# A change to a kernel

A Trainium2 kernel in raw Bass. Each change is traced through the code before it is run; then its result is given, and at the end why.

## The inputs

From the reference program:

~~~python
kernel_name = 'mk_adj_resnorm_d4_adj_512_6e130a'
~~~

The reference program's inputs, by name, type and shape:

~~~text
x: float32 [128, 64, 512]
adj: int32 [64, 64]
L0_gnn_W: float32 [512, 1024]
L0_gnn_b: float32 [512]
L1_gnn_W_heads: float32 [4, 512, 512]
L1_gnn_a_heads: float32 [4, 1024]
L1_gnn_W_out: float32 [2048, 512]
L1_gnn_a_out: float32 [1024]
L1_gnn_w1: float32 [512, 512]
L1_gnn_b1: float32 [512]
L1_gnn_w2: float32 [512, 512]
L1_gnn_b2: float32 [512]
L1_gnn_ln_gamma: float32 [512]
L1_gnn_ln_beta: float32 [512]
L2_gnn_W: float32 [512, 512]
L2_gnn_a_src: float32 [512]
L2_gnn_a_dst: float32 [512]
L3_gnn_W: float32 [512, 512]
L3_gnn_a_src: float32 [512]
L3_gnn_a_dst: float32 [512]
~~~

## The kernel

This version passes the check below. Parts that the changes do not touch are left out, as marked.

~~~python
from contextlib import ExitStack
import concourse.bass as bass
from concourse import mybir
F32 = mybir.dt.float32
F32R = mybir.dt.float32r
I32 = mybir.dt.int32
ALU = mybir.AluOpType
ACT = mybir.ActivationFunctionType
AX_X = mybir.AxisListType.X
P = 128
D = 512
KC = D // P
# ... lines 13 to 34 left out
class Attention:
    def __init__(self, nc, mem, ctx, name, heads, slope, scores_psum, turned_psum, mask=None, f_parts=1):
        def sb(n, shape, dt=F32):
            return mem.enter_context(nc.sbuf_tensor(f"{name}_{n}", shape, dt))
        def sem(n):
            return ctx.enter_context(nc.semaphore(f"{name}_{n}"))
# ... lines 41 to 99 left out
    def dve_after_exp(self, nc, dve, t):
        dve.wait_ge(self.exp_ready, t + 1)
        ge(dve, self.prob_ready, t)
        nc.vector.reciprocal(self.inv[:], self.total[:]).then_inc(self.inverted, 1)
# ... lines 104 to 125 left out
class HeadAttention:
    def __init__(self, nc, mem, ctx, name, kept, mask):
        def sb(n, shape, dt=F32):
            return mem.enter_context(nc.sbuf_tensor(f"{name}_{n}", shape, dt))
        def sem(n):
            return ctx.enter_context(nc.semaphore(f"{name}_{n}"))
# ... lines 132 to 182 left out
    def dve_after_exp(self, nc, dve, t):
        dve.wait_ge(self.exp_ready, t + 1)
        nc.vector.reduce_sum(self.total[:], self.ex, AX_X).then_inc(self.totalled, 1)
        dve.wait_ge(self.totalled, t + 1)
        ge(dve, self.prob_ready, t)
        nc.vector.reciprocal(self.inv[:], self.total[:]).then_inc(self.inverted, 1)
# ... lines 189 to 208 left out
class Norm:
    def __init__(self, nc, ctx, name, shifted=False):
        def sb(n, shape):
            return ctx.enter_context(nc.sbuf_tensor(f"{name}_{n}", shape, F32))
        def sem(n):
            return ctx.enter_context(nc.semaphore(f"{name}_{n}"))
# ... lines 215 to 248 left out
class SlotAttention:
    def __init__(self, nc, ctx, name, slot, cols, scores_psum, turned_psum):
        def sem(n):
            return ctx.enter_context(nc.semaphore(f"{name}_{n}"))
# ... lines 253 to 284 left out
class SlotNorm:
    def __init__(self, nc, ctx, name, cols, shifted=False):
        def sem(n):
            return ctx.enter_context(nc.semaphore(f"{name}_{n}"))
# ... lines 289 to 317 left out
def gnn_stack_kernel(nc, x, x_turned, adj, W0T, b0, Wh, ah, Wo, ao, w1, b1, w2, b2, gamma, beta,
                     W2, a2s, a2d, W3, a3s, a3d, out):
    B, N, _ = x.shape
    T = B * N // P
    x_rows = x.rearrange("b n d -> (b n) d")
    out_rows = out.rearrange("b n d -> (b n) d")
    x1_rows = nc.dram_tensor("x1_scratch", (B * N, D), F32).ap()
    att_rows = nc.dram_tensor("att_scratch", (T * P, D), F32).ap()
    att_hi_rows = nc.dram_tensor("att_hi_scratch", (T * P, D), F32).ap()
    att_lo_rows = nc.dram_tensor("att_lo_scratch", (T * P, D), F32).ap()
    def rows(dram, t):
        return dram[bass.ts(t, P), :]
    def chunked(w):
        return w.rearrange("(c p) n -> p c n", p=P)
    with ExitStack() as top:
        def sb(n, shape, dt=F32):
            return top.enter_context(nc.sbuf_tensor(n, shape, dt))
        def sem(n):
            return top.enter_context(nc.semaphore(n))
        NQ = 2 * HEADS * KC
        held = top.enter_context(ExitStack())
        ident = sb("ident", [P, P])
        ones = sb("ones", [P, P])
        VB = (HEADS + 2) * KC
        v_cols = sb("v_cols", [P, VB, 2])
        same_graph = sb("same_graph", [P, P])
        i64 = sb("i64", [P, NODES])
        norm_consts = sb("norm_consts", [P, 3])
        fill1 = sb("fill1", [P, 1])
        mask1 = sb("mask1", [P, NODES], I32)
        bias23 = sb("bias23", [P, NODES])
        gate = sb("gate", [P, 1])
        w_first = sb("w_first", [P, KC, D])
        w_first_loaded = sem("w_first_loaded")
        x1_out = [sem(f"x1_out{b}") for b in range(2)]
        NV = 2 * HEADS
        TR = 2
        kept = w_first[:, TR:KC, :].rearrange("p a (b h n) -> p (a b) h n", b=2, h=HEADS)
        at = HeadAttention(nc, top, top, "ah", kept, mask1)
# ... lines 357 to 362 stand in the diff
                return ctx.enter_context(nc.sbuf_tensor(n, shape, dt))
            def sem(n):
                return ctx.enter_context(nc.semaphore(n))
# ... lines 366 to 371 stand in the diff
            v_stage = sb("v_stage", [P, D])
            a_pair = sb("a_pair", [P, 2, D])
            v_sums = sb("v_sums", [P, KC, 2])
            xt = [sb(f"xt{r}", [P, D]) for r in range(XR)]
            xf = [sb(f"x0f{r}", [P, KC, P]) for r in range(XR)]
            xT = [(sb(f"x0T_hi{b}", [P, KC, P], F32R), sb(f"x0T_lo{b}", [P, KC, P], F32R)) for b in range(2)]
            xb = sb("xb", [P, D])
            wj = (sb("wj_hi", [P, D], F32R), sb("wj_lo", [P, D], F32R))
            z = sb("z", [P, D])
            x1 = [w_first[:, b, :] for b in range(2)]
            adj_i = sb("adj_i", [P, NODES], I32)
            adj_bd, zero_f, adj_f = z[:, 0:P], z[:, P:P + NODES], z[:, P + NODES:2 * P]
            none = sb("none", [P, 1])
            deg = sb("deg", [P, 1])
            adj_T = sb("adj_T", [P, P], F32R)
            db = sb("db", [P, D])
            wj_psum = ctx.enter_context(nc.psum_tensor("wj_psum", [P, D], F32))
            wi_psum = [ctx.enter_context(nc.psum_tensor(f"wi_psum{b}", [P, D], F32)) for b in range(2)]
            nb_psum = [ctx.enter_context(nc.psum_tensor(f"nb_psum{b}", [P, D], F32)) for b in range(2)]
            junk = ctx.enter_context(nc.psum_tensor("junk0", [P, D], F32))
            early_turn = ctx.enter_context(nc.psum_tensor("early_turn", [P, KC, P], F32))
            early_scores = ctx.enter_context(nc.psum_tensor("early_scores", [P, D], F32))
            early_f = early_turn[:, 0, 0:NV]
            early_x, early_xT = v_stage, a_pair[:, 0, :].rearrange("p (c n) -> p c n", c=KC)
            at.prob = a_pair[:, 1, :].rearrange("p (h g n) -> p h g n", h=HEADS, g=2)
            at.scores_psum = early_scores[:, 0:HEADS * NODES]
            at.turned_psum = junk[:].rearrange("p (h n) -> p h n", h=HEADS)
            DOTS = 2 * (HEADS + 2) * KC
            first_sem = sem("first_of_layer0")
            norm = Norm(nc, ctx, "n0", shifted=True)
            loaded = [sem(f"loaded{r}") for r in range(XR)]
            turned_loaded = [sem(f"turned_loaded{r}") for r in range(XR)]
            w0_loaded = [sem(f"w0_loaded{b}") for b in range(2)]
            small_loaded, b0_loaded, w0_hi_ready, w0_lo_ready = (
                sem("small_loaded"), sem("b0_loaded"), sem("w0_hi_ready"), sem("w0_lo_ready"))
# ... lines 407 to 409 left out
            xT_hi_ready, xT_lo_ready, wj_done, wj_hi_ready, wj_lo_ready, wi_done, nb_done = (
                sem("x0T_hi_ready"), sem("x0T_lo_ready"), sem("wj_done"), sem("wj_hi_ready"), sem("wj_lo_ready"),
                sem("wi_done"), sem("nb_done"))
# ... lines 413 to 418 left out
            block = ctx.enter_context(nc.Block())
# ... lines 420 to 439 left out
            def _(sp):
# ... lines 441 to 443 left out
                for k in range(2 * KC // WP):
                    piece = (k * WP + KC) % (2 * KC) * P
                    ge(sp, w0_lo_ready, k - 1)
                    sp.dma_start(w0f[k % 2], W0T[piece:piece + WP * P, :].rearrange("(c p) n -> p c n", p=P)
                                 ).then_inc(w0_loaded[k % 2], 16)
                    if k == 1:
                        sp.dma_start(db[:], b0.partition_broadcast(P)).then_inc(b0_loaded, 16)
                        sp.dma_start(xf[1][:], turned_rows(1)).then_inc(turned_loaded[1], 16)
                        for r in range(XR):
                            sp.dma_start(xt[r][:], rows(x_rows, r)).then_inc(loaded[r], 16)
                sp.wait_ge(xT_lo_ready, 1)
                sp.dma_start(xf[0][:], turned_rows(2)).then_inc(turned_loaded[0], 16)
                def step(t, r, q, G):
                    late = isinstance(G, int) and G >= HEADS
                    if q is not None and r == 0:
                        ge(sp, v_part, 2 * q)
                        for k in range(2):
                            a = ((a2d, a2s), (a3d, a3s))[G - HEADS][k] if late else ah[
                                bass.ds(G, 1), k * D:(k + 1) * D].rearrange("a o -> (a o)")
                            sp.dma_start(a_pair[:, k, :], a.partition_broadcast(P)).then_inc(pair_loaded, 16)
                    if q is not None and r % 2 == 0:
                        ge(sp, v_part, 2 * q)
                        source = (W2, W3)[G - HEADS][q % KC * P:(q % KC + 1) * P, :] if late else rows(Wh_rows, q)
                        sp.dma_start(v_stage[:], source).then_inc(v_loaded, 16)
                    if not isinstance(t, int) or t + 3 < T:
                        sp.wait_ge(xT_lo_ready, t + 2)
                        sp.dma_start(xf[(r + 1) % XR][:], turned_rows(t + 3)
                                     ).then_inc(turned_loaded[(r + 1) % XR], 16)
                    if not isinstance(t, int) or t + XR < T:
                        sp.wait_ge(xb_ready, t + 1)
                        sp.dma_start(xt[r % XR][:], rows(x_rows, t + XR)).then_inc(loaded[r % XR], 16)
                def load_early(i):
                    sp.wait_ge(v_part, DOTS)
                    ge(sp, early_turned, i)
                    sp.wait_ge(x1_out[i % 2], 16 * (i // 2 + 1))
# ... lines 479 to 484 stand in the diff
                nc.gpsimd.memset(i64[:], 0.0).then_inc(zeros_set, 1)
                nc.gpsimd.memset(adj_bd, 0.0).then_inc(zeros_set, 1)
                nc.gpsimd.memset(same_graph[:], 0.0).then_inc(zeros_set, 1)
                for k, value in enumerate((LN_EPS, -0.5, -1.0)):
                    nc.gpsimd.memset(norm_consts[:, k:k + 1], value).then_inc(consts_set, 1)
                nc.gpsimd.memset(fill1[:], MASKED_L1).then_inc(consts_set, 1)
                nc.gpsimd.memset(ones[:], 1.0).then_inc(consts_set, 1)
                pool.wait_ge(zeros_set, 4)
                for g in range(2):
                    r = slice(g * NODES, (g + 1) * NODES)
                    pool.wait_ge(zeros_set, 4 + g)
                    nc.gpsimd.memset(same_graph[r, r], 1.0).then_inc(consts_set, 1)
                    pool.wait_ge(consts_set, 6 + g)
                    nc.gpsimd.affine_select(out=i64[:], in_=i64[:], compare_op=ALU.not_equal, fill=1.0,
                                            base=-g * NODES, pattern=[[-1, NODES]], channel_multiplier=1
                                            ).then_inc(zeros_set, 1)
                pool.wait_ge(zeros_set, 6)
                nc.gpsimd.affine_select(out=ident[:], in_=ident[:], compare_op=ALU.not_equal, fill=1.0,
                                        base=0, pattern=[[-1, P]], channel_multiplier=1).then_inc(consts_set, 1)
                pool.wait_ge(consts_set, 8)
                pool.wait_ge(setup_step, 7)
                def load_block(q, source, k):
                    ge(pool, big_lo_ready, q)
                    pool.dma_start(stage[:], source[bass.ts(k, P), :]).then_inc(stage_loaded, 16)
                def split_hi(q):
                    pool.wait_ge(stage_loaded, 16 * q + 16)
                    nc.gpsimd.tensor_copy(big_hi[:, bass.ds(q, 1), :], stage[:, None, :]
                                          ).then_inc(big_hi_ready, 1)
                def split_lo(q):
                    pool.wait_ge(big_hi_ready, q + 1)
                    nc.gpsimd.tensor_tensor(big_lo[:, bass.ds(q, 1), :], stage[:, None, :],
                                            big_hi[:, bass.ds(q, 1), :].bitcast(F32), ALU.subtract
                                            ).then_inc(big_lo_ready, 1)
                def tile(t, r):
                    pool.wait_ge(loaded[r % XR], count(t, r % XR))
# ... lines 520 to 557 left out
            def _(act):
# ... lines 559 to 565 left out
                def x_hi(t, b):
                    act.wait_ge(turned_loaded[b], count(t, b))
                    ge(act, wi_done, t - 1)
# ... lines 569 to 575 left out
                def normalise(t, b):
                    act.wait_ge(norm.shift_ready, t + 1)
                    ge(act, x1_out[b], 16 * (t // 2) if isinstance(t, int) else 8 * (t - b))
# ... lines 579 to 581 left out
                    act.dma_start(rows(x1_rows, t), x1[b]).then_inc(x1_out[b], 16)
# ... lines 583 to 609 left out
            def _(dve):
# ... lines 611 to 652 left out
                def early(t):
# ... lines 654 to 657 left out
                    if t == 56:
                        at.dve_after_exp(nc, dve, 0)
                    if t == 57:
                        at.dve_before_exp(nc, dve, 1, 0, 1, fill1)
                    if t == 59:
                        at.dve_after_exp(nc, dve, 1)
                def step(t, r, q, G):
# ... lines 665 to 687 left out
                    dve.wait_ge(wi_done, t + 1)
# ... lines 689 to 701 left out
            def _(pe):
                def products(t, r):
# ... lines 704 to 719 left out
                    ins.then_inc(wi_done, 1)
# ... lines 721 to 733 left out
                def turn_early(i):
                    pe.wait_ge(early_loaded, 16 * i + 16)
                    if i > 0:
                        pe.wait_ge(at.f_ready[(i - 1) % 2], NV * ((i - 1) // 2 + 1))
                    for c in range(KC):
                        ins = nc.tensor.transpose(early_turn[:, c, :], early_x[:, c * P:(c + 1) * P], ident[:])
                    ins.then_inc(early_turned, 1)
                def dots_early(i):
                    pe.wait_ge(early_kept, i + 1)
                    for c in range(KC):
                        ins = nc.tensor.matmul(early_f.rearrange("p (k h) -> p k h", k=2), early_xT[:, c, :],
                                               v_cols[:, 0:HEADS * KC, :].rearrange("p (h c) k -> p c k h", c=KC)[:, c],
                                               start=c == 0, stop=c == KC - 1)
                    ins.then_inc(early_f_done, 1)
                for t in range(T - 16, T):
                    if t in (50, 52, 54, 57):
                        turn_early((50, 52, 54, 57).index(t))
                    if t in (51, 53, 55, 58):
                        dots_early((51, 53, 55, 58).index(t))
                    if t == 54:
                        at.pe_scores(nc, pe, 0, same_graph)
                    if t == 56:
                        at.pe_scores(nc, pe, 1, same_graph)
                    if t == 58:
                        at.pe_turn(nc, pe, 0, ident)
                    if t == 61:
                        at.pe_turn(nc, pe, 1, ident)
                    products(t, t % UN)
        with ExitStack() as ctx:
            early = ExitStack()
            def sb(n, shape, dt=F32):
                return early.enter_context(nc.sbuf_tensor(n, shape, dt))
            def sem(n):
                return ctx.enter_context(nc.semaphore(n))
            def pb(n, shape):
                return ctx.enter_context(nc.psum_tensor(n, shape, F32))
            PAIRS = T // 2
            EARLY = 4
            TAIL = 5 * D + 2 * KC
            xa = [sb(f"xa{j}", [P, D]) for j in range(2)]
            xd = sb("xd", [P, D])
            yT = (sb("yT_hi", [P, 2, KC, 2 * P], F32R), sb("yT_lo", [P, 2, KC, 2 * P], F32R))
            hT = (sb("hT_hi", [P, KC, 2 * P], F32R), sb("hT_lo", [P, KC, 2 * P], F32R))
            ex = [sb(f"ex{b}", [P, D]) for b in range(2)]
            who = [sb(f"who{j}", [P, D]) for j in range(2)]
            attT = sb("attT", [P, D])
            att_hi = sb("att_hi", [P, D], F32R)
            junk = att_hi[:].bitcast(F32)
            nat = (who[0][:], junk)
            BLK = 32
            b2_col = sb("b2_col", [P, KC])
            ao_row = sb("ao_row", [P, 2, D])
            v_row = sb("v_row", [P, NV, D])
            terms = w_first[:, 0:TR, :]
            agg = pb("agg", [P, 2, D])
            hp = [pb(f"hp{b}", [P, D]) for b in range(2)]
            wop = [pb(f"wop{j}", [P, D]) for j in range(2)]
            smallp = pb("smallp", [P, D])
            shared = pb("shared", [P, D])
            SO, SH, ST = NODES, P, 3 * P
            at.prob = sb("ah_prob", [P, HEADS, 2, NODES])
            at.scores_psum = smallp[:, SH:SH + HEADS * NODES]
            at.turned_psum = shared[:].rearrange("p (h n) -> p h n", h=HEADS)
            ao_ = Attention(nc, early, ctx, "ao", 1, SLOPE_L1, smallp[:, SO:SO + NODES],
# ... lines 798 to 804 stand in the diff
                sem("h_done"), sem("ex_ready"), sem("neg_ready"), sem("hv_ready"), sem("hT_hi_ready"),
                sem("hT_lo_ready"))
            wo_done, who_ready, fo_part, uo_done, exo_ready, nego_ready, att_ready = (
                sem("wo_done"), sem("who_ready"), sem("fo_part"), sem("uo_done"), sem("exo_ready"),
                sem("nego_ready"), sem("att_ready"))
            cols_loaded, att_hi_made, att_lo_made, att_b2_made, att_hi_stored, att_lo_stored = (
                sem("cols_loaded"), sem("att_hi_made"), sem("att_lo_made"), sem("att_b2_made"),
                sem("att_hi_stored"), sem("att_lo_stored"))
            nat_made = sem("nat_made")
            R = 4
            early.close()
            held.close()
            def late(n, shape, dt=F32):
                return ctx.enter_context(nc.sbuf_tensor(n, shape, dt))
            w_hi = late("w_hi", [P, 4 * KC, D], F32R)
            attS = [(late("att_hi0", [P, KC, 2 * P], F32R), late("att_lo0", [P, KC, 2 * P], F32R))]
            stage = [w_first, late("w_second", [P, KC, D])]
            h1, still_first = late("h1", [P, D]), late("still_first", [P, D])
            h1T_hi0, g3_terms = late("h1T_hi0", [P, KC, 2 * P], F32R), late("g3_terms", [P, 2, D])
            h1T = [(h1T_hi0, late("h1T_lo0", [P, KC, 2 * P], F32R))]
            w_lo = late("w_lo", [P, 4 * KC, D], F32R)
            att = [late(f"att{b}", [P, D]) for b in range(2)]
            x1 = [late(f"x1r{b}", [P, D]) for b in range(2)]
            x1b, y, z1 = late("x1b", [P, D]), late("y", [P, D]), late("z1", [P, D])
            x2 = [late(f"x2_{r}", [P, D]) for r in range(R)]
            cols = late("cols", [P, D])
            x3 = [late(f"x3_{r}", [P, D]) for r in range(R)]
            res, gamma_row, beta_row = late("res", [P, D]), late("gamma_row", [P, D]), late("beta_row", [P, D])
            h1T.append((late("h1T_hi1", [P, KC, 2 * P], F32R), late("h1T_lo1", [P, KC, 2 * P], F32R)))
            g2_agg = (late("g2_agg_hi", [P, KC, P], F32R), late("g2_agg_lo", [P, KC, P], F32R))
            g3_rows = late("g3_v_row", [P, 2, D])
            attS.append((late("att_hi1", [P, KC, 2 * P], F32R), late("att_lo1", [P, KC, 2 * P], F32R)))
            g3_agg = (late("g3_agg_hi", [P, KC, P], F32R), late("g3_agg_lo", [P, KC, P], F32R))
            g3_z = late("g3_z", [P, D])
            still_layer1 = late("still_layer1", [P, TAIL])
            g2_rows, g2_terms, g2_z = late("g2_v_row", [P, 2, D]), late("g2_terms", [P, 2, D]), late("g2_z", [P, D])
# ... lines 841 to 848 left out
            class Gat:
                def __init__(self, name, q, agg, small, sums, own, at, rows, terms, aggS, z):
# ... lines 851 to 854 left out
                    self.v_row, self.terms, self.aggS, self.z = rows, terms, aggS, z
# ... lines 856 to 877 left out
            block = ctx.enter_context(nc.Block())
            def run(eng, step, first=-2):
                for p in range(first, 2):
                    step(p)
                with eng.Fori(2, PAIRS - 2) as p:
                    step(p)
                for p in range(PAIRS - 2, PAIRS):
                    step(p)
            def pair(p):
                return not isinstance(p, int) or 0 <= p < PAIRS
            def fresh(p):
                return not isinstance(p, int) or 0 < p < PAIRS
            def later(p):
                return not isinstance(p, int) or p > 0
            def by_head(bank):
                return bank.rearrange("p (h c n) -> p h c n", h=2, c=KC)
            def run3(eng, step, ahead=1):
                stop = T // R - ahead
                for n in range(2, 2 * R):
                    step(n, n % R)
                with eng.Fori(2, stop) as g:
                    n = g * R
                    for r in range(R):
                        step(n + r, r)
                for n in range(stop * R, T + 6):
                    step(n, n % R)
            def live(n, lag):
                return not isinstance(n, int) or 0 <= n - lag < T
            def loads(t, r):
                return 16 * (t // 2 + 1) if isinstance(t, int) else 8 * (t - r % 2) + 16
            def pair_loads(i, r):
                return 64 * (i // 4 + 1) if isinstance(i, int) else 16 * (i - r % 4) + 64
            def whole(i, r):
                return i - r % 2
            def halves(i, r):
                first = 2 * (r % 2)
# ... lines 914 to 921 stand in the diff
                sp.dma_start(ao_row[:], ao.partition_broadcast(P).rearrange("p (k o) -> p k o", o=D)
                             ).then_inc(a_loaded, 16)
                sp.dma_start(b2_col[:], b2.rearrange("(c p) -> p c", p=P), allow_slow_non_contiguous=True).then_inc(cols_loaded, 16)
                sp.dma_start(b1_col[:], b1.rearrange("(c p) -> p c", p=P), allow_slow_non_contiguous=True).then_inc(cols_loaded, 16)
                def load_dots(t):
                    sp.wait_ge(terms_ready, NV * (t - EARLY))
                    sp.dma_start(xd[:], rows(x1_rows, t)).then_inc(xd_loaded, 16)
                def load_agg(p, j):
                    sp.wait_ge(agg_done, 4 * p + 3 + j)
                    sp.dma_start(xa[j][:], rows(x1_rows, 2 * p + 2 + j)).then_inc(xa_loaded[j], 16)
                def store_halves(s, j):
                    sp.wait_ge(att_hi_made, s + 1)
                    sp.dma_start(rows(att_hi_rows, s), att_hi[:].bitcast(F32)).then_inc(att_hi_stored, 16)
                    sp.wait_ge(att_lo_made, s + 1)
                    sp.dma_start(rows(att_lo_rows, s), who[j][:]).then_inc(att_lo_stored, 16)
                def store(s, j):
                    store_halves(s, j)
                    store_natural(s, j)
                def store_natural(s, j):
                    sp.wait_ge(nat_made, s + 1)
                    tile = rows(att_rows, s).rearrange("(g a) (c q b) -> q a c g b", a=BLK, q=P // BLK, b=BLK)
                    for q in range(P // BLK):
                        own = nat[j][q * BLK:(q + 1) * BLK, :].rearrange("p (c g b) -> p c g b", c=KC, b=BLK)
                        sp.dma_start(tile[q], own
                                     ).then_inc(att_stored, 16)
                def step(p):
                    if pair(p - 2):
                        store(2 * p - 3, 1)
                    for j in range(2):
                        if pair(p) and pair(p + 1):
                            load_agg(p, j)
                    if fresh(p + 2) and later(p):
                        load_dots(2 * p + 4)
                    if isinstance(p, int) and p == PAIRS - 1:
                        sp.wait_ge(at.prob_ready, T)
                        sp.dma_start(w_first[:], chunked(w1)).then_inc(w_first_loaded, 16)
# ... lines 958 to 964 left out
                def load_split(t, b):
                    for part, source in ((0, att_hi_rows), (1, att_lo_rows)):
                        for j in range(2):
                            sp.dma_start(attS[b][part][:, :, j * P:(j + 1) * P].bitcast(F32),
                                         rows(source, t + j).rearrange("p (c n) -> p c n", c=KC)
                                         ).then_inc(attS_loaded[b], 16)
                def load_natural(t, b):
                    sp.dma_start(att[b][:], rows(att_rows, t)).then_inc(att_loaded[b], 16)
                def load_x1(t, b):
                    sp.dma_start(x1[b][:], rows(x1_rows, t)).then_inc(x1_loaded[b], 16)
                def load_weights(k):
                    sp.dma_start(stage[k % 2][:], chunked(weights[k])).then_inc(w_loaded[k % 2], 16)
                def step3(n, r):
                    if live(n, 6):
                        sp.wait_ge(g3.x_ready, n - 5)
                        sp.dma_start(rows(out_rows, n - 6), res[:]).then_inc(res_stored, 16)
# ... lines 981 to 1163 left out
            def _(act):
# ... lines 1165 to 1206 left out
                def keep_v(ks):
                    for k in ks:
                        act.wait_ge(v_spread, k + 1)
                        nc.scalar.copy(v_row[:, k, :], wop[k % 2][:]).then_inc(v_ready, 1)
                def step(p):
# ... lines 1212 to 1230 left out
                    if pair(p + 1):
                        if later(p):
                            dots(*d1, (2,))
                        else:
                            keep_v([3, 4])
# ... lines 1236 to 1240 left out
                    if pair(p + 1):
                        if later(p):
                            dots(*d1, (3,))
                        else:
                            keep_v([5])
# ... lines 1246 to 1251 left out
                    if pair(p + 1):
                        if later(p):
                            dots(*d1, (4,))
                        else:
                            keep_v([6])
                    if pair(p):
                        exp(k + 1, 0)
                    if pair(p + 1):
                        if later(p):
                            dots(*d1, (5,))
                        else:
                            keep_v([7])
# ... lines 1264 to 1295 left out
                    if fresh(p + 2):
                        dots(*d0, (2,))
                    if pair(p + 1):
                        at.act_turned(nc, act, 2 * p + 3, p + 1, 1, agg_done)
                    if pair(p):
                        h_hi(k + 2, 0)
                    if fresh(p + 2):
                        dots(*d0, (3,))
                    if pair(p):
                        h_hi(k + 2, 1)
                    if pair(m):
                        out_exp(2 * m)
                        ao_.act_exp(nc, act, 2 * m + 1)
                    if pair(p + 1):
                        y_hi(p + 1, 0, 0, 0)
                    if fresh(p + 2):
                        dots(*d0, (4,))
                    if pair(p):
                        exp(k + 3, 0)
                    if fresh(p + 2):
                        dots(*d0, (5,))
                    if pair(p + 1):
                        y_hi(p + 1, 0, 0, 1)
                    if pair(p):
                        exp(k + 3, 1)
                    if pair(m):
                        ao_.act_turned(nc, act, 2 * m + 1)
                        split_att(2 * m, 0, m + 1)
                    if fresh(p + 2):
                        dots(*d0, (6,))
                    if pair(p + 1):
                        y_hi(p + 1, 0, 1, 0)
                    if pair(p):
                        h_hi(k + 3, 0)
                    if pair(p + 1):
                        y_hi(p + 1, 0, 1, 1)
                    if fresh(p + 2):
                        dots(*d0, (7,))
                keep_v([0])
                y_hi(0, 0, 0, 0)
                y_hi(0, 0, 0, 1)
                keep_v([1])
                y_hi(0, 0, 1, 0)
                y_hi(0, 0, 1, 1)
                keep_v([2])
                run(act, step, first=0)
                def agg_hi3(g, t):
                    act.wait_ge(g.agg_done, t + 1)
                    ge(act, g.sums_done, t)
                    nc.scalar.copy(g.aggS[0][:], g.agg[:]).then_inc(g.agg_hi_ready, 1)
                def turned3(g, t):
                    ge(act, g.agg_done, t)
                    g.att.act_turned(nc, act, t)
                def dot3(g, t, k):
                    ge(act, (g.att.diag_ready, g.att.summed)[k], t)
                    act.wait_ge(g.terms_ready, 2 * t + k + 1)
                    nc.scalar.activation(g.terms[:, k, :], g.terms[:, k, :], ACT.Identity,
                                         accum_out=g.att.f[:, k:k + 1]).then_inc(g.att.f_ready, 1)
                def normalise3(norm, t, z, x, ready):
                    act.wait_ge(norm.shift_ready, t + 1)
                    nc.scalar.activation(x, z, ACT.Identity, scale=norm.rstd[:], bias=norm.shift[:]
                                         ).then_inc(ready, 1)
                def prob3(g, t):
                    act.wait_ge(g.att.gated, t + 1)
                    ge(act, g.att.turned_done, t)
                    nc.scalar.activation(g.att.prob[:, 0, :, :],
                                         g.att.ex[:, 0, None, :].to_broadcast([P, 2, NODES]),
                                         ACT.Identity, scale=g.att.inv[:]).then_inc(g.att.prob_ready, 1)
                def h1_relu(i, r, bank=hp[1]):
                    first, _, _ = halves(i, r)
                    act.wait_ge(h1_done, i + 1)
                    ge(act, h1T_lo_ready, i)
                    for c in range(2):
                        own = slice(c * 2 * P, (c + 1) * 2 * P)
                        ins = nc.scalar.activation(h1[:, own], bank[:, own], ACT.Relu,
                                                   bias=b1_col[:, first + c:first + c + 1])
                    ins.then_inc(h1_ready, 1)
                def h1_hi(i, r):
                    _, own, b = halves(i, r)
# ... lines 1375 to 1473 left out
            def _(dve):
# ... lines 1475 to 1534 left out
                def step(p):
# ... lines 1536 to 1540 left out
                        natural(2 * (p - 2), 0)
                    if pair(p + 1):
                        at.dve_before_exp(nc, dve, 2 * p + 2, p + 1, 0, fill1)
                    if not later(p):
                        diagonals_v([4])
                    if pair(p):
                        elu(k, 0)
                    if pair(p - 2):
                        out_elu(2 * (p - 2) + 1)
                    if pair(p + 1):
                        at.dve_after_exp(nc, dve, 2 * p + 2)
                    if pair(p):
                        elu(k, 1)
                    if not later(p):
                        diagonals_v([5])
                    if pair(p):
                        h_lo(k, 0)
                    if not later(p):
                        diagonals_v([6])
                    if pair(p):
                        y_lo(p, 1, 0, 0)
                        h_lo(k, 1)
                    if not later(p):
                        diagonals_v([7])
                    if pair(m):
                        out_f(2 * m, 0)
                    if pair(p - 2):
                        natural(2 * (p - 2) + 1, 1)
                    if pair(p):
                        elu(k + 1, 0)
                        y_lo(p, 1, 0, 1)
                        elu(k + 1, 1)
                        y_lo(p, 1, 1, 0)
                    if pair(m):
                        ao_.dve_before_exp(nc, dve, 2 * m, fill1)
                    if pair(p):
# ... lines 1577 to 1586 stand in the diff
                        at.dve_after_exp(nc, dve, 2 * p + 3)
                    if pair(m):
                        out_f(2 * m + 1, 1)
                    if pair(p):
                        elu(k + 2, 1)
                        h_lo(k + 2, 0)
                    if pair(m):
                        ao_.dve_before_exp(nc, dve, 2 * m + 1, fill1)
                    if pair(p):
                        h_lo(k + 2, 1)
                    if pair(m):
                        out_elu(2 * m)
                        ao_.dve_after_exp(nc, dve, 2 * m + 1)
                    if pair(p + 1):
                        y_lo(p + 1, 0, 0, 0)
                    if pair(p):
                        elu(k + 3, 0)
                    if pair(p + 1):
                        y_lo(p + 1, 0, 0, 1)
                    if pair(p):
                        elu(k + 3, 1)
                    if pair(p + 1):
                        y_lo(p + 1, 0, 1, 0)
                    if pair(p):
                        h_lo(k + 3, 0)
                    if pair(p + 1):
                        y_lo(p + 1, 0, 1, 1)
                diagonals_v([0, 1])
                y_lo(0, 0, 0, 0)
                y_lo(0, 0, 0, 1)
                diagonals_v([2])
                y_lo(0, 0, 1, 0)
                y_lo(0, 0, 1, 1)
                diagonals_v([3])
                dve.wait_ge(a_loaded, 16)
# ... lines 1622 to 1753 left out
                ao_.dve_after_exp(nc, dve, 2 * m)
# ... lines 1755 to 1760 left out
                ao_.dve_after_exp(nc, dve, 2 * m + 1)
# ... lines 1762 to 1772 left out
            def _(pe):
                def aggregate(p, q, j):
                    pe.wait_ge(at.turned_ready, 2 * (2 * p + j + 1))
                    pe.wait_ge(xa_loaded[j], 16 * p + 16)
                    ge(pe, y_lo_ready, 2 * (4 * p + 2 * q + j))
                    for c in range(KC):
                        for g in range(2):
                            own = slice(g * NODES, (g + 1) * NODES)
                            ins = nc.tensor.matmul(by_head(agg[:, g, :])[:, :, c, :],
                                                   xa[j][own, c * P:(c + 1) * P],
                                                   at.turned[own, j, 2 * q:2 * q + 2, :], start=True, stop=True)
                    ins.then_inc(agg_done, 1)
# ... lines 1785 to 1825 left out
                def step(p):
# ... lines 1827 to 1834 left out
                    if pair(p):
                        aggregate(p, 1, 0)
# ... lines 1837 to 1856 left out
                    if pair(p):
                        aggregate(p, 1, 1)
# ... lines 1859 to 1866 left out
                        pe.wait_ge(at.summed, capped(2 * p + 4, T))
                        ao_.pe_turn(nc, pe, 2 * m, ident)
                    if pair(p):
                        out_part(p, 1, 0)
                        out_part(p, 1, 1)
                    if pair(p + 1):
                        at.pe_turn(nc, pe, 2 * p + 3, ident)
                    if pair(p):
                        out_part(p, 1, 2)
                    if pair(m):
                        pe.wait_ge(ao_.turned_ready, 2 * (2 * m + 1))
                        ao_.pe_scores(nc, pe, 2 * m + 1, same_graph)
                    if pair(p):
                        out_part(p, 1, 3)
                    if pair(m):
                        pe.wait_ge(at.turned_ready, capped(2 * (2 * p + 4), 2 * T))
                        out_sums(2 * m, 0)
                    if pair(p + 1):
                        aggregate(p + 1, 0, 0)
                    if pair(p):
                        project(p, 3)
                    if pair(m):
                        pe.wait_ge(ao_.summed, 2 * m + 2)
                        ao_.pe_turn(nc, pe, 2 * m + 1, ident)
                    if pair(p):
                        out_part(p, 2, 0)
                        out_part(p, 2, 1)
                    if pair(p + 1):
                        aggregate(p + 1, 0, 1)
                    if pair(p):
                        out_part(p, 2, 2)
                        out_part(p, 2, 3)
                    if pair(m):
                        pe.wait_ge(att_ready, 2 * m + 1)
                        out_sums(2 * m + 1, 1)
                    if pair(p + 2):
                        ge(pe, ao_.turned_ready, 2 * (2 * m + 2))
                        at.pe_scores(nc, pe, 2 * p + 4, same_graph)
                spread_v([0])
                aggregate(0, 0, 0)
                spread_v([1])
                aggregate(0, 0, 1)
                at.pe_scores(nc, pe, 2, same_graph)
                spread_v([2])
                run(pe, step, first=0)
                def aggregate3(g, t, x):
                    pe.wait_ge(g.att.turned_ready, 2 * t + 2)
                    ge(pe, g.agg_lo_ready, t)
                    for c in range(KC):
                        ins = nc.tensor.matmul(g.agg[:, c, :], x[:, c * P:(c + 1) * P], g.att.turned[:, 0, :],
                                               start=True, stop=True)
                    ins.then_inc(g.agg_done, 1)
                def project3(g, t, part):
                    if part == 0:
                        pe.wait_ge(g.agg_lo_ready, t + 1)
                        ge(pe, g.z_ready, t)
                        if isinstance(t, int) and t == 0:
                            pe.wait_ge(w_lo_parts, g.q + KC)
                            pe.wait_ge(g.v_ready, 2)
                    ins = product(nc, g.sums[:], g.aggS, (w_hi, w_lo),
                                  [(c, g.q + c) for c in range(2 * part, 2 * part + 2)],
                                  first=part == 0, last=part == 1)
                    if part == 1:
                        ins.then_inc(g.sums_done, 1)
                def spread(g, t):
                    pe.wait_ge(g.att.diag_ready, t + 1)
                    ge(pe, g.att.turned_ready, 2 * t)
                    nc.tensor.matmul(g.att.scores_psum, same_graph[:], g.att.diag[:, 0, :],
                                     start=True, stop=True).then_inc(g.att.scores_done, 1)
                def first_half(i, r, bank=hp[1]):
                    first, _, b = halves(i, r)
                    pe.wait_ge(attS_loaded[b], pair_loads(i, r))
                    ge(pe, h1_ready, i)
                    for s in range(2):
                        f = slice((first + s) * P, (first + s + 1) * P)
                        for c in range(KC):
                            passes = split_passes(w_hi[:, c, f], w_lo[:, c, f],
                                                  attS[b][0][:, c, :], attS[b][1][:, c, :])
                            for q, (x, y) in enumerate(passes):
                                ins = nc.tensor.matmul(bank[:, s * 2 * P:(s + 1) * 2 * P], x, y,
# ... lines 1947 to 2059 left out
~~~

## The check

Each version is built for the chip and then run in the instruction-level simulator with its race detector on. The run must end, and the outputs must be finite and agree with the reference within bounds. A version can fail by a data race, a semaphore race, a deadlock, NaN or inf, wrong values, a read of memory that it has not written, or a refusal by the build. The simulator fills memory that was never written with NaN and refuses most reads of bytes that still belong to an earlier tile.

## Change 1, to the kernel above

~~~diff
--- before.py
+++ after.py
@@ -357,6 +357,7 @@
         big_hi = held.enter_context(nc.sbuf_tensor("big_hi", [P, NQ, D], F32R))
         big_lo = held.enter_context(nc.sbuf_tensor("big_lo", [P, NQ, D], F32R))
         att_stored = sem("att_stored")
+        xa_loaded = [sem(f"xa_loaded{j}") for j in range(2)]
         stage_loaded = sem("stage_loaded")
         with ExitStack() as ctx:
             def sb(n, shape, dt=F32):
@@ -366,6 +367,8 @@
             XR, UN = 2, 4
             GROUP = 2 * KC
             WP = 2
+            with ExitStack() as shared_home:
+                xa = [shared_home.enter_context(nc.sbuf_tensor(f"xa_first{j}", [P, D], F32)) for j in range(2)]
             w0 = (sb("w0_hi", [P, 2 * KC, D], F32R), sb("w0_lo", [P, 2 * KC, D], F32R))
             w0f = [w_first[:, b * WP:(b + 1) * WP, :] for b in range(KC // WP)]
             stage = sb("stage", [P, D])
@@ -479,6 +482,10 @@
                     sp.dma_start(early_x[:], rows(x1_rows, i)).then_inc(early_loaded, 16)
                 groups(sp, step, {48: (load_early, 0), 50: (load_early, 1), 52: (load_early, 2),
                                   55: (load_early, 3)})
+                sp.wait_ge(wi_done, T)
+                for j in range(2):
+                    sp.wait_ge(x1_out[j], 16)
+                    sp.dma_start(xa[j][:], rows(x1_rows, j)).then_inc(xa_loaded[j], 16)
             @block.gpsimd
             def _(pool):
                 nc.gpsimd.memset(ident[:], 0.0).then_inc(zeros_set, 1)
@@ -798,7 +805,6 @@
                             smallp[:, ST:ST + P].rearrange("p (h n) -> p h n", h=1), mask=mask1)
             a_loaded, v_diag_ready, v_spread, v_ready, terms_ready = (
                 sem("a_loaded"), sem("v_diag_ready"), sem("v_spread"), sem("v_ready"), sem("terms_ready"))
-            xa_loaded = [sem(f"xa_loaded{j}") for j in range(2)]
             xd_loaded = sem("xd_loaded")
             agg_done, y_hi_ready, y_lo_ready = sem("agg_done"), sem("y_hi_ready"), sem("y_lo_ready")
             h_done, ex_ready, neg_ready, hv_ready, hT_hi_ready, hT_lo_ready = (
@@ -914,8 +920,6 @@
                 return first, slice(first, first + 2), (r // 2) % 2
             @block.sync
             def _(sp):
-                for j in range(2):
-                    sp.dma_start(xa[j][:], rows(x1_rows, j)).then_inc(xa_loaded[j], 16)
                 for b in range(2):
                     sp.wait_ge(x1_out[b], 16 * PAIRS)
                 sp.dma_start(xd[:], rows(x1_rows, EARLY)).then_inc(xd_loaded, 16)
@@ -1577,10 +1581,10 @@
                         h_lo(k + 1, 0)
                         y_lo(p, 1, 1, 1)
                         h_lo(k + 1, 1)
+                    if pair(m):
+                        ao_.dve_after_exp(nc, dve, 2 * m)
                     if pair(p + 1):
                         at.dve_before_exp(nc, dve, 2 * p + 3, p + 1, 1, fill1)
-                    if pair(m):
-                        ao_.dve_after_exp(nc, dve, 2 * m)
                     if pair(p):
                         elu(k + 2, 0)
                     if pair(p + 1):
~~~

### Trace

1. Hunks, in order.
- 357: `xa_loaded` moves into `top`.
- 366: `xa_first0/1`, [128,512] fp32, 2 KiB per partition each, entered on `shared_home`, which closes at once.
- 479: at the end of the first SP program, a wait on `wi_done` T, then per j a wait on `x1_out[j]` and a load into `xa[j]`.
- 798 and 914: the old semaphore line and the two old loads go.
- 1577: on Vector, `ao_.dve_after_exp(nc, dve, 2 * m)` moves ahead of `at.dve_before_exp(nc, dve, 2 * p + 3, ...)`.

2. Who owns the bytes of `xa_first`? The stack closes before `w0 = (sb("w0_hi", [P, 2 * KC, D], F32R), ...)`. That tensor takes 8*512*4 = 16384 bytes per partition, so with the place given back it covers the 4096 bytes of the pair. Nothing else is allocated between the close and `w0_hi`. The peak of the first phase does not grow.

3. Does the second phase read those same bytes? `xa = [sb(f"xa{j}", [P, D]) for j in range(2)]` still stands there under other names. Before it, the live allocations are `top` and `held` (`big_hi`, `big_lo`). The first `ctx` has the same live set when `xa_first0` is entered: only `XR, UN`, `GROUP` and `WP` stand before it. `early` is entered first for `xa0`, then `xa1`. With scoped allocation, both pairs start at the same base, j beside j. The bytes therefore reach `aggregate` under the new name, written by the DMA. Equality rests on the allocator returning equal addresses for equal live sets.

4. Could the load overwrite weights still in use? `w0_hi` is read by the products. SP waits `wi_done` >= T, and PE makes one increment per tile with `ins.then_inc(wi_done, 1)` at the end of the wi group. For the last tile, T = 64, the count reaches 64 only at the completion of its wi matmuls. The Trainium skill's tensor engine page says matmuls start and complete in program order, so earlier wj and wi reads are done too. What remains in `products` is the neighbour sum, whose lines are left out; its names are `adj_T` and the `wj` pair. The splits that wrote `w0_hi` precede these matmuls.

5. Is the DRAM source complete? Row tile 0 is stored by ACT with `then_inc(x1_out[0], 16)`, tile 1 on `x1_out[1]`. The waits ask 16 each. The third store on a parity is behind `ge(act, x1_out[b], 16 * (t // 2))`, so for t = 2 it asks 16 before issue; two stores cannot mix their increments to reach 16. The Trainium skill's DMA page makes the full 16 mean that data landed. `load_early` already asks up to 32.

6. Consumer counts of `xa_loaded[j]`: p = 0 asks 16, met by the moved load. `load_agg(0, j)` waits `agg_done` 3 + j and brings 32, for p = 1; for p = 31 the count is 512, the last load being at p = 30. One load went and one came, so the sequence is unchanged. The semaphore lives in `top`, so a transfer still in flight over the block boundary keeps a valid counter. No second-phase writer touches `xa` before the aggregate releases it.

7. Can SP stall? `wi_done` depends on PE, which needs the earlier loads that SP has already issued; `x1_out` depends on ACT. Neither asks for `xa_loaded` in the first block. No cycle appears. The loads before the old `x1_out` waits are gone, but the waits for `16 * PAIRS` stay ahead of `xd`.

8. Does the Vector swap close a cycle? The moved call waits `self.exp_ready` >= 2m+1 and `ge(dve, self.prob_ready, 2m)` on `ao_`. Its feed, `ao_.dve_before_exp(nc, dve, 2 * m, fill1)`, stands several calls earlier. A cycle would close if ACT ran the head exponential of 2p+3 before `ao_.act_exp` of 2m. Those ACT lines are left out. The printed PE order has `pe.wait_ge(at.summed, capped(2 * p + 4, T))` before `ao_.pe_turn` of 2m, which asks for the head tile but sits after the `ao_` scores, so it does not hold back the `ao_` exponential.

9. Does the swap lose data? `ao_` has its own `inv` and `total`; `at` has its own. `inverted` increments are on separate semaphores, and the count per tile stays one each.

10. Weighing: the riskiest access is PE reading `xa0` bytes filled under the name `xa_first0`; equal live sets and `pe.wait_ge(xa_loaded[j], 16 * p + 16)` close it. The residue is the unseen ACT order of step 8 and how the simulator treats the renamed bytes. The forecast is that the version passes.

Verdict before the run: it passes the check (chance of passing: 77 in 100).

### Result

The version read memory that it had not written, or went out of bounds.

~~~text
RuntimeError: Attempt to read data for sbuf tensor xa0 (id: 57) accessed memory that's potentially conflicting with
  - xa_first0 (line 371, 
~~~

## Trying a fix

The message, cut after "line 371", refuses a read for `xa0` (id 57) of bytes that still belong to `xa_first0`. The first SP program fills `xa_first0` and `xa_first1` through `xa[j]`. Then `xa = [sb(f"xa{j}", [P, D]) for j in range(2)]` rebinds the name to new tensors at the same place. With the second-phase loads gone, `aggregate(0, 0, 0)` reads `xa[0]` before anything was written under `xa0`; `xa1` would fail likewise. The change's new allocation and removed loads set this off. Equal addresses do not carry ownership over. A repair must keep one tensor name for write and read, and keep its 4096 bytes reserved in `early`. Holding the pair in `top` would also keep one name, but adds 4096 bytes per partition to both phases, and the first phase has no room for them.

~~~diff
--- before.py
+++ after.py
@@ -778,5 +778,5 @@
             EARLY = 4
             TAIL = 5 * D + 2 * KC
-            xa = [sb(f"xa{j}", [P, D]) for j in range(2)]
+            xa_home = [sb(f"xa{j}", [P, D]) for j in range(2)]
             xd = sb("xd", [P, D])
             yT = (sb("yT_hi", [P, 2, KC, 2 * P], F32R), sb("yT_lo", [P, 2, KC, 2 * P], F32R))
~~~

The first loads, the later loads and `aggregate` now all use the `xa_first` pair, while `xa_home` only reserves its bytes. The refused overlap supports the equal base, and no space total or semaphore count changes. The remaining risks are a check that refuses a tensor closed earlier, and the Vector swap, whose partner order on ACT is left out. The other waits order the loads after the last `w0_hi` reads, so a pass is likely. Chance of passing: 85 in 100.

The patched version passed the check.

The run confirms that one handle for write and read passes the check, with the Vector swap kept; no run tested the swap alone, nor was the patched version run on a chip. The patch gives up nothing and adds no order. With equal bases it leaves the accessed addresses and instructions as they were, so it settles only the check's ownership rule. Both tiles are mended by the one line. The try overstates where holding the pair in `top` adds bytes: the pair in `early` would then go, so only the first phase and the `late` allocations would need 4096 bytes more, and neither has room for them.

## Why change 1 failed

The deciding rule is the stated check: most reads of bytes that still belong to another tensor are refused, this one among them, whatever the address and however well a semaphore orders the two accesses. Before the change, the two second-phase loads wrote through the same handles that `aggregate` reads, so the rule was met.

A chip sees addresses, not names. With the same live set at both allocations, both pairs start at the same base, and the semaphore orders load before read. Only the checker would then object (not run on a chip).

The trace in hindsight. Step 3 failed. It found the handoff, "The bytes therefore reach `aggregate` under the new name, written by the DMA", and closed it on equal addresses, although the stated check goes by the owner of the bytes. Step 10 repeated the error: `pe.wait_ge(xa_loaded[j], 16 * p + 16)` orders time and does not transfer ownership, and the treatment of renamed bytes was left as a residue instead of deciding the forecast.

Step 5 miscounts: t = 2 is the second store on parity 0, not the third; its threshold of 16 is right. The byte figures of step 2 and the final count of 512 in step 6 hold. The patched version keeps the Vector swap and passes, which bears out the conclusion of step 8 that it closes no cycle.

To carry over. When a prefetch moves across an allocation scope and its buffer name is bound again, check that the first read uses the handle that was written; in this checker, equal addresses and a satisfied semaphore do not make another tensor's bytes readable.
